# A change to a kernel

A Trainium2 kernel in raw Bass. Each change is traced through the code before it is run; then its result is given, and at the end why.

## The inputs

From the reference program:

~~~python
kernel_name = 'mk_conv_preact_d2_conv_nchw384_r2_e15f68'
~~~

The reference program's inputs, by name, type and shape:

~~~text
x: float32 [16, 192, 32, 32]
L0_conv_in_proj_w: float32 [844, 192]
L0_conv_conv_w: float32 [448, 1, 3, 3]
L0_conv_conv_b: float32 [448]
L0_conv_dt_bias: float32 [12]
L0_conv_A_log: float32 [12]
L0_conv_D: float32 [12]
L0_conv_norm_w: float32 [384]
L0_conv_norm_b: float32 [384]
L0_conv_out_proj_w: float32 [192, 384]
L1_conv_W_proj: float32 [416, 192]
L1_conv_b_proj: float32 [416]
L1_conv_A_log: float32 [192, 16]
L1_conv_D: float32 [192]
L1_conv_dt_bias: float32 [192]
L1_conv_W_out: float32 [192, 192]
L1_conv_b_out: float32 [192]
~~~

## The kernel

This version passes the check below. Parts that the changes do not touch are left out, as marked.

~~~python
from contextlib import ExitStack
import concourse.bass as bass
from concourse import mybir
ALU = mybir.AluOpType
ACT = mybir.ActivationFunctionType
F32 = mybir.dt.float32
BF16 = mybir.dt.bfloat16
AX_X = mybir.AxisListType.X
P = 128
B, C, H, W = 16, 192, 32, 32
L = H * W
Q = 128
NCH = L // Q
CB_ = C - P
# ... lines 15 to 17 left out
DI = 384
NS = 32
NH = 12
HD = 32
XM = DI // P
# ... lines 23 to 29 left out
PROJ1 = 2 * C + 2 * S1
DG = P // S1
NDG = C // DG
HALF = L // 2
CPH = HALF // Q
UNITS = 2 * NDG
SLOTS = UNITS
FILLS = 9
FILL_AT = (4, 4, 5, 5, 6, 6, 7, 8, 8)
CONV_AT = 6
TAPS = (6, 6, 6, 6, 6, 6, 5, 3, 4, 4, 4, 3, 4)
CONV_GROUPS = ((0, 0), (1, 0), (3, 0), (2, 0), (0, 1), (1, 1), (2, 1))
SSD_AT = 14
SSD_LAST = 9
# ... lines 44 to 49 stand in the diff
MID = 1
P1_TILES = (("dA", 0), ("xA", 0), ("B", 0), ("C", 0), ("xdB", 0), ("xdB", 1), ("dA", 1), ("xA", 1), ("B", 1), ("C", 1))
# ... lines 52 to 59 stand in the diff
    def at(self, n, k):
        return n * self.per_image + k
class Steps:
    def __init__(self, eng, raised, n):
        self.eng, self.raised, self.n, self.done = eng, raised, n, 0
    def __call__(self, ins):
        self.done += 1
        ins.then_inc(self.raised.sem, 1)
        self.eng.wait_ge(self.raised.sem, self.raised.at(self.n, self.done))
def build(nc, scratch, x_d, inw_d, cw_d, cb_d, dtb_d, alog0_d, d0_d, nw_d, nb_d, outw_d,
          wp_d, bp_d, alog1_d, d1_d, dtb1_d, wo_d, bo_d, out_d):
    with ExitStack() as ctx:
        def sb(name, shape, dt=F32):
            return ctx.enter_context(nc.sbuf_tensor(name, shape, dt))
        def sem(name):
            return ctx.enter_context(nc.semaphore(name))
        def sig(name, per_image):
            return Signal(sem(name), per_image)
# ... lines 78 to 84 stand in the diff
        P1_BANKS = (3, 4, 5, 6, 7, 0, 5, 6, 7, 5)
        ident = sb("ident", [P, P])
        identb = sb("identb", [P, P], BF16)
# ... lines 88 to 94 stand in the diff
        wt0a = sb("wt0a", [P, PROJ0])
        wt0b = sb("wt0b", [CB_, PROJ0])
        wo0 = sb("wo0", [P, XM, C])
        wt1a = sb("wt1a", [P, WCOLS])
        wt1b = sb("wt1b", [CB_ + 2, WCOLS])
# ... lines 100 to 107 stand in the diff
        aneg0 = sb("aneg0", [P, NH])
        dcol = sb("dcol", [P, XM])
        diagd = sb("diagd", [P, XM, P])
        nwc = sb("nwc", [P, XM])
        nbc = sb("nbc", [P, XM])
        aneg1 = sb("aneg1", [P, NDG])
        d1c = sb("d1c", [P, 2])
        boc = sb("boc", [P, 2])
# ... lines 116 to 130 left out
        bcacc = sb("bcacc", [P, HALF])
# ... lines 132 to 145 left out
        cbt = sb("cbt", [P, 2, Q])
        att = sb("att", [P, 2, NH, Q])
        xw = sb("xw", [P, 2, DI])
# ... lines 149 to 155 left out
        yzt = sb("yzt", [P, 2, XM, Q])
        x1a = [sb(f"x1a{p}", [P, L]) for p in range(2)]
        x1b = [sb(f"x1b{p}", [CB_, L]) for p in range(2)]
        xcm = [sb(f"xcm{p}", [P, 3, HALF]) for p in range(2)]
        brep = [sb(f"brep{p}", [P, L]) for p in range(2)]
        crep = [sb(f"crep{p}", [P, L]) for p in range(2)]
        delta = sb("delta", [P, 3, HALF])
# ... lines 163 to 175 stand in the diff
        s_const = sem("constants_made")
        s_pool = sem("pool_constants")
        s_wload = sem("weights_loaded")
        s_wps = sem("weight_transposed")
        s_wev = sem("weight_copied")
        s_prep = sem("weights_prepared")
# ... lines 182 to 228 left out
        p1_copied = sig("p1_copied", 10)
# ... lines 230 to 236 left out
        kept_second = sig("kept_second", 16 * 2)
        delta_read = [sig(f"delta_read{k}", 16 * UNITS // RING) for k in range(RING)]
        u_read = [sig(f"u_read{k}", 16 * UNITS // RING) for k in range(RING)]
        w_made = sig("w_made", UNITS)
        decay_ready = sig("decay_ready", UNITS)
# ... lines 242 to 254 stand in the diff
        dve_mid_steps = sig("dve_mid_steps", DVE_MID_STEPS)
        act_mid_steps = sig("act_mid_steps", ACT_MID_STEPS)
        block = ctx.enter_context(nc.Block())
        def bc(ap, shape):
            return ap.to_broadcast(shape)
        def chunk_at(s, stage):
            c, odd = divmod(s - SSD_AT - stage, 2)
# ... lines 262 to 270 left out
        nat0 = attv[:, 0:7 * C].rearrange("p (r c) -> p r c", c=C)
        nato = attv[:, 7 * C:11 * C].rearrange("p (r c) -> p r c", c=DI)
        natp = attv[:, 11 * C:15 * C].rearrange("p (r c) -> p r c", c=C)
        natw = y0[:, 0, :].rearrange("p (r c) -> p r c", c=C)
# ... lines 275 to 308 left out
        def _(sp):
            n = [0]
            def load(dst, src):
                sp.dma_start(dst, src, allow_slow_non_contiguous=True).then_inc(s_wload, 16)
                n[0] += 1
            def load_x(k):
                sp.dma_start(xa[:, :], x_d[k, 0:P, :]).then_inc(x_loaded.sem, 16)
                sp.dma_start(xb[:, :], x_d[k, P:C, :]).then_inc(x_loaded.sem, 16)
# ... lines 317 to 324 left out
            load(natw[0:CB_, 1, :], wo_d[P:C, :])
# ... lines 326 to 336 left out
            for s in range(S1):
                load(aneg1[s * DG:(s + 1) * DG, :], alog1_d.rearrange("(g d) n -> n d g", d=DG)[s, :, :])
            load(d1c[:, 0:1], d1_d[0:P].rearrange("(p a) -> p a", a=1))
            for h in range(2):
                load(d1c[h * CB_:(h + 1) * CB_, 1:2], d1_d[P:C].rearrange("(p a) -> p a", a=1))
            sp.wait_ge(s_const, 1)
            load(boc[:, 0:1], bo_d[0:P].rearrange("(p a) -> p a", a=1))
            load(boc[0:CB_, 1:2], bo_d[P:C].rearrange("(p a) -> p a", a=1))
            bp = bp_d.rearrange("(a n) -> a n", a=1)
            for d, s0, w in ((0, 0, C), (COL_D, C, P), (COL_DB, C + P, CB_)):
                load(wt1b[CB_:CB_ + 1, d:d + w], bp[:, s0:s0 + w])
            load(bbc[CB_:CB_ + 1, :], bp[:, 2 * C:2 * C + 2 * S1])
# ... lines 349 to 351 left out
            def keep(par, which, src, piece, done):
                if piece == MID:
                    for h in range(2):
                        sp.dma_start(scratch[par, which, P:C, h * HALF:(h + 1) * HALF],
                                     src[h * CB_:(h + 1) * CB_, MID, :]).then_inc(done.sem, 16)
                else:
# ... lines 358 to 364 stand in the diff
                    sp.wait_ge(scanned.sem, scanned.at(b, i - RING + 1))
                for which, (dst, read) in enumerate(((drep, delta_read), (urep, u_read))):
                    if which == 1 and i == P // DG - 1:
                        sp.wait_ge(kept_mid.sem, kept_mid.at(b, 16 * 4))
                    if which == 1 and i == NDG - 1:
                        sp.wait_ge(kept_second.sem, kept_second.at(b, 16 * 2))
                    src = scratch[par, which, g * DG:(g + 1) * DG, hf * HALF:(hf + 1) * HALF]
# ... lines 372 to 379 stand in the diff
                        for at, piece, kept in ((MID_STORE_AT, MID, kept_mid), (LAST_STORE_AT, 2, kept_second)):
                            if s == at:
                                sp.wait_ge(delta_ready.sem, delta_ready.at(b, piece + 1))
                                keep(par, 0, delta, piece, kept)
                                sp.wait_ge(u1_later.sem, u1_later.at(b, piece))
                                keep(par, 1, u1, piece, kept)
                        read_repeated(b, s, par, end)
                    if load_next and s == PRE_AT + RING:
                        sp.wait_ge(x1_ready.sem, x1_ready.at(b + 1, 2 * NCH))
                        load_x(b + 2)
                if first:
                    sp.wait_ge(u1_first.sem, u1_first.at(b + 1, 1))
                    keep(1 - par, 1, u1, 0, kept_first)
                    if scan:
                        sp.wait_ge(scanned.sem, scanned.at(b, UNITS - RING + 1))
# ... lines 395 to 397 left out
            with sp.Fori(0, (B - 4) // 2) as i:
# ... lines 399 to 404 left out
            sp.wait_ge(stored.sem, B * 32)
        @block.gpsimd
        def _(pool):
            done = [0]
            def made_before(ins):
                done[0] += 1
                ins.then_inc(s_pool, 1)
                pool.wait_ge(s_pool, done[0])
            made_before(nc.gpsimd.memset(wt1b[CB_:CB_ + 2, :], 0.0))
            nc.gpsimd.memset(boc[:, :], 0.0).then_inc(s_const, 1)
            pool.wait_ge(s_const, 1)
            made_before(nc.gpsimd.memset(xnb[CB_:CB_ + 2, :], 1.0))
            for t in (ident, identb, maskneg):
                made_before(nc.gpsimd.memset(t[:, :], 0.0))
# ... lines 419 to 424 stand in the diff
            for t in (ident, identb):
                made_before(nc.gpsimd.affine_select(out=t[:, :], in_=t[:, :], compare_op=ALU.not_equal, fill=1.0,
                                                    base=0, pattern=[[-1, P]], channel_multiplier=1))
            made_before(nc.gpsimd.affine_select(out=upper[:, :], in_=upper[:, :], compare_op=ALU.is_ge, fill=0.0,
                                                base=0, pattern=[[1, P]], channel_multiplier=-1))
            made_before(nc.gpsimd.affine_select(out=maskneg[:, :], in_=maskneg[:, :], compare_op=ALU.is_ge,
                                                fill=MASKED, base=0, pattern=[[1, P]], channel_multiplier=-1))
            for t, off in ((ga, 0), (gb, P)):
                v = t[:, :].rearrange("p (q r) -> p q r", r=GROUP)
                made_before(nc.gpsimd.affine_select(out=v, in_=v, compare_op=ALU.is_ge, fill=0.0, base=off,
                                                    pattern=[[-GROUP, 43], [0, GROUP]], channel_multiplier=1))
                made_before(nc.gpsimd.affine_select(out=v, in_=v, compare_op=ALU.is_ge, fill=0.0,
# ... lines 437 to 440 left out
            pool.wait_ge(s_prep, PREPS)
# ... lines 442 to 444 left out
            def scaled_x(n, c):
# ... lines 446 to 450 left out
                nc.gpsimd.tensor_tensor(xw[:, c % 2, :].rearrange("p (h d) -> p h d", d=HD),
                                        xtok[:, c % 2, 0:DI].rearrange("p (h d) -> p h d", d=HD),
                                        bc(wend[:, c, :].unsqueeze(2), [P, NH, HD]), ALU.mult).then_inc(xw_ready.sem, 1)
            def attention(n, c, h0, h1):
# ... lines 455 to 457 left out
                nc.gpsimd.tensor_tensor(a, a, bc(cbt[:, c % 2, :].unsqueeze(1), [P, h1 - h0, Q]),
                                        ALU.mult).then_inc(att_ready.sem, 1)
# ... lines 460 to 479 left out
            def second_half(n, s, par):
                for piece in (MID, 2):
                    if s == piece + 1:
                        pool.wait_ge(delta_ready.sem, delta_ready.at(n, piece + 1))
                        pool.wait_ge(p1_copied.sem, p1_copied.at(n, (K_MID, K_X2)[piece - 1]))
                        nc.gpsimd.tensor_tensor(u1[:, piece, :], delta[:, piece, :], xcm[par][:, piece, :], ALU.mult).then_inc(u1_later.sem, 1)
            def states_by_c(n, i, par, prev):
                hf = i // NDG
                pool.wait_ge(scanned.sem, scanned.at(n, i + 1))
                if i == 0:
                    pool.wait_ge(p1_copied.sem, p1_copied.at(n, K_C))
# ... lines 491 to 497 stand in the diff
                for s in range(SLOTS if scan or first else 2):
                    if s < 2:
                        if end:
                            states_by_c(b - 1, UNITS - 2 + s, 1 - par, False)
                    elif scan:
                        states_by_c(b, s - 2, par, end)
                    if scan:
                        second_half(b, s, par)
                    if first:
# ... lines 507 to 509 left out
        def _(act):
            nc.scalar.preload_act_table_set(EXP_LN)
            for j, (_, n, kn, outs) in enumerate(jobs):
                act.wait_ge(s_wps, j + 1)
                for dst, s, w in outs:
                    src = bank[j % 8][0:kn, s:s + w]
                    if len(dst.shape) == 3:
                        src = bc(src.unsqueeze(2), [kn, w, DG])
                    nc.scalar.copy(dst, src).then_inc(s_wev, 1)
            act.wait_ge(s_wload, 16 * NLOADS)
            for s0, d in ((0, COL_B), (S1, COL_C)):
                nc.scalar.copy(wt1b[CB_:CB_ + 1, d:d + P].rearrange("p (n d) -> p n d", d=DG),
                               bc(bbc[CB_:CB_ + 1, s0:s0 + S1].unsqueeze(2), [1, S1, DG])).then_inc(s_wev, 1)
            nc.scalar.activation(aneg0[:, :], aneg0[:, :], ACT.Exp).then_inc(s_wev, 1)
            nc.scalar.activation(aneg1[:, :], aneg1[:, :], ACT.Exp).then_inc(s_wev, 1)
            act.wait_ge(s_prep, PREPS)
            def copy_fill(n, k):
                ps = bank[FILL_BANKS[k % 3]]
                act.wait_ge(fill_ps.sem, fill_ps.at(n, k + 1))
                if k == 6:
                    ins = nc.scalar.copy(dtx[:, :, :].rearrange("p c h -> p (c h)"), ps[:, 0:NCH * NH])
                elif k == 4:
                    ins = nc.scalar.copy(bcpad[:, 1:17, 1:W + 1], ps[:, :].rearrange("p (r w) -> p r w", w=W))
                elif k == 5:
# ... lines 534 to 540 left out
            def exp_rows(n, c, r):
# ... lines 542 to 546 left out
                for k in range(HPB):
                    h = HPB * r + k
                    ins = nc.scalar.activation(att[:, c % 2, h, :], bank[ROW_BANKS[r]][:, k * Q:(k + 1) * Q], ACT.Exp,
                                               bias=ncs[:, c, h:h + 1])
                ins.then_inc(row_exp.sem, 1)
            def first_block(n, s, step, par, last, again):
# ... lines 553 to 555 left out
                if s == 10:
                    act.wait_ge(dtx_ready.sem, dtx_ready.at(n, 1))
                    step(nc.scalar.activation(dte[:, :, :], dtx[:, :, :], ACT.Abs))
                    nc.scalar.activation(dte[:, :, :], dte[:, :, :], ACT.Exp, scale=-1.0).then_inc(dte_ready.sem, 1)
                    act.wait_ge(dte_ready.sem, dte_ready.at(n, 1))
                    nc.scalar.activation(dtl[:, :, :], dte[:, :, :], ACT.Ln, bias=1.0).then_inc(dtl_ready.sem, 1)
                if s == 12:
                    act.wait_ge(csum_ready.sem, csum_ready.at(n, 1))
                    nc.scalar.activation(lndt[:, :, :], lndt[:, :, :], ACT.Ln).then_inc(lndt_ready.sem, 1)
                    nc.scalar.activation(cexp[:, :, :, :], csum[:, :, :, :], ACT.Exp).then_inc(cexp_ready.sem, 1)
                    nc.scalar.activation(wend[:, :, :], wend[:, :, :], ACT.Exp).then_inc(wexp_ready.sem, 1)
# ... lines 567 to 580 left out
                if c >= 0:
# ... lines 582 to 586 left out
                    nc.scalar.copy(xtok[:, c % 2, :], bank[B_XY][:, 0:DI + NS]).then_inc(xt_copied.sem, 1)
# ... lines 588 to 590 left out
                    nc.scalar.copy(cbt[:, c % 2, :], bank[B_CBT][:, 0:Q]).then_inc(cbt_copied.sem, 1)
# ... lines 592 to 596 left out
            def silu(n, s):
                if s in SILU_AT:
                    half = SILU_AT.index(s)
                    act.wait_ge(conv_done.sem, conv_done.at(n, (4, 7)[half]))
                    for m in range(XM):
                        v = xs[m][:, half * HALF:(half + 1) * HALF]
                        nc.scalar.activation(v, v, ACT.Silu, bias=cb[:, m:m + 1]).then_inc(silu_done.sem, 1)
                    if half == 0:
                        for h in range(2):
                            for k, dst in enumerate((bs, cs_)):
                                r = 64 * h + NS * k
                                nc.scalar.activation(dst[:, h * HALF:(h + 1) * HALF], bcacc[r:r + NS, :], ACT.Silu,
                                                     bias=cb[r:r + NS, XM:XM + 1]).then_inc(silu_done.sem, 1)
                    nc.scalar.preload_act_table_set(EXP_LN)
            def copy_projected(n, k, par, last, again):
                act.wait_ge(p1_ps.sem, p1_ps.at(n, k + 1))
                if k == 0 and last:
# ... lines 614 to 620 stand in the diff
                if what == "xdB":
                    rows_h = slice(h * CB_, (h + 1) * CB_)
                    nc.scalar.copy(xcm[par][rows_h, MID, :], ps[0:CB_, :])
                    nc.scalar.copy(delta[rows_h, MID, :], ps[CB_:P, :]).then_inc(p1_copied.sem, 1)
                else:
                    dst = {"dA": delta[:, PIECE[h], :], "xA": xcm[par][:, PIECE[h], :],
                           "B": brep[par][:, h * HALF:(h + 1) * HALF], "C": crep[par][:, h * HALF:(h + 1) * HALF]}[what]
                    nc.scalar.copy(dst, ps[:, :]).then_inc(p1_copied.sem, 1)
            def softplus_parts(n, h, step):
                cc = slice(h, h + 1)
                act.wait_ge(p1_copied.sem, p1_copied.at(n, (1, K_MID, K_D2)[h]))
                act.wait_ge(y_ps.sem, y_ps.at(n, NCH))
                step(nc.scalar.activation(sp_e[:, cc, :], delta[:, cc, :], ACT.Abs))
                nc.scalar.activation(sp_e[:, cc, :], sp_e[:, cc, :], ACT.Exp, scale=-1.0).then_inc(spe_ready.sem, 1)
                act.wait_ge(spe_ready.sem, spe_ready.at(n, h + 1))
                nc.scalar.activation(sp_l[:, cc, :], sp_e[:, cc, :], ACT.Ln, bias=1.0).then_inc(spl_ready.sem, 1)
            def second_half(n, s, par, step):
                if s == 0:
                    softplus_parts(n, MID, step)
                for k in range(K_MID, K_ALL):
                    if s == k - K_MID:
# ... lines 642 to 682 stand in the diff
                    if first:
                        first_block(b + 1, s, step, 1 - par, scan, end)
                    if scan:
# ... lines 686 to 697 stand in the diff
                    if first:
                        silu(b + 1, s)
                assert not first or step.done == ACT_STEPS, step.done
            passes(act, run)
# ... lines 702 to 714 stand in the diff
            def channel_stats(t, k, n, h):
                return nc.vector.bn_stats(st[0:n, k, h, :], t[:, h * HALF:(h + 1) * HALF])
            def channel_moments():
                nc.vector.memset(spare[:, :], 0.0)
                nc.vector.bn_aggr(mv[:, 0, :], st[:, 0, :, :].rearrange("p a s -> p (a s)")).then_inc(stats_ready.sem, 1)
                nc.vector.bn_aggr(mv[0:CB_, 1, :], st[0:CB_, 1, :, :].rearrange("p a s -> p (a s)")).then_inc(stats_ready.sem, 1)
            def group_deviation(n, g, step):
                dve.wait_ge(gmean_ps.sem, gmean_ps.at(n, g + 1))
                step(nc.vector.tensor_scalar(gm[:, :], bank[3][:, 0:2], 1.0 / GROUP, None, ALU.mult))
                step(nc.vector.tensor_tensor(gd[:, :], mv[:, :, 0], gm[:, :], ALU.subtract))
                step(nc.vector.tensor_tensor(gd[:, :], gd[:, :], gd[:, :], ALU.mult))
                nc.vector.tensor_tensor(gq[:, :], gd[:, :], mv[:, :, 1], ALU.add).then_inc(gdev_ready.sem, 1)
            def group_variance(n, g):
                dve.wait_ge(gvar_ps.sem, gvar_ps.at(n, g + 1))
                nc.vector.tensor_scalar(gv[:, :], bank[4][:, 0:2], 1.0 / GROUP, GEPS, ALU.mult, ALU.add).then_inc(gve_ready.sem, 1)
            def normalise_groups(n, g, ta, tb):
                dve.wait_ge(grstd_ready.sem, grstd_ready.at(n, g + 1))
                nc.vector.tensor_scalar(xna[:, :], ta, gm[:, 0:1], gr[:, 0:1], ALU.subtract, ALU.mult).then_inc(xn_ready.sem, 1)
                nc.vector.tensor_scalar(xnb[0:CB_, :], tb, gm[0:CB_, 1:2], gr[0:CB_, 1:2],
                                        ALU.subtract, ALU.mult).then_inc(xn_ready.sem, 1)
            def conv_tap(n, k, step):
# ... lines 736 to 739 left out
                image, acc = (cpad[m], xs[m][:, h * HALF:(h + 1) * HALF]) if m < XM else (bcpad, bcacc[:, :])
                r0 = h * H // 2 + t // 3
                accv = acc.rearrange("p (r w) -> p r w", w=W)
                win = image[:, r0:r0 + H // 2, t % 3:t % 3 + W]
                if t == 0:
                    ins = nc.vector.tensor_scalar(accv, win, cw[:, m, 0:1], None, ALU.mult)
                else:
                    ins = nc.vector.scalar_tensor_tensor(accv, win, cw[:, m, t:t + 1], accv, ALU.mult, ALU.add)
# ... lines 748 to 756 left out
            def carry_state(n, c, step):
# ... lines 758 to 763 left out
                nc.vector.tensor_tensor(state[:, :], state[:, :], bank[B_STATE][0:NS, 0:DI], ALU.add).then_inc(state_ready.sem, 1)
            def from_state(n, c):
                dve.wait_ge(inter_ps.sem, inter_ps.at(n, c))
                nc.vector.tensor_tensor(yint[:, c % 2, :].rearrange("p (h d) -> p h d", d=HD),
                                        bank[B_STATE][:, 0:DI].rearrange("p (h d) -> p h d", d=HD),
                                        bc(cexp[:, 0, c, :].unsqueeze(2), [P, NH, HD]), ALU.mult).then_inc(yint_ready.sem, 1)
            def chunk_output(n, c, step):
# ... lines 771 to 775 left out
                else:
                    dve.wait_ge(yint_ready.sem, yint_ready.at(n, c))
                    ins = nc.vector.tensor_tensor(y0[:, c % 2, :], yint[:, c % 2, :], bank[B_XY][:, 0:DI], ALU.add)
# ... lines 779 to 783 left out
                nc.vector.tensor_scalar(lve[:, c % 2:c % 2 + 1], lmv[:, c % 2, 1:2], LEPS, None, ALU.add).then_inc(lve_ready.sem, 1)
            def normalise(n, c):
                dve.wait_ge(lrs_ready.sem, lrs_ready.at(n, c + 1))
                nc.vector.tensor_scalar(y0[:, c % 2, :], y0[:, c % 2, :], lmv[:, c % 2, 0:1], lrs[:, c % 2:c % 2 + 1],
                                        ALU.subtract, ALU.mult).then_inc(ynorm_ready.sem, 1)
            def gate(n, c):
# ... lines 790 to 792 left out
                nc.vector.tensor_tensor(yz, yz, bank[B_GATE][:, 0:DI], ALU.mult).then_inc(gated.sem, 1)
            def residual(n, c, par):
                dve.wait_ge(o0_ps.sem, o0_ps.at(n, c + 1))
                t = slice(c * Q, (c + 1) * Q)
                nc.vector.tensor_tensor(x1a[par][:, t], bank[B_OUT][:, 0:Q], xa[:, t], ALU.add).then_inc(x1_ready.sem, 1)
                nc.vector.tensor_tensor(x1b[par][:, t], bank[B_OUT][0:CB_, Q:2 * Q], xb[:, t], ALU.add).then_inc(x1_ready.sem, 1)
            def first_block_soon(n, s, step, par, last, again):
# ... lines 800 to 807 left out
                if s == 9:
                    dve.wait_ge(fill_copied.sem, fill_copied.at(n, 7))
                    nc.vector.tensor_tensor(dtx[:, :, :], dtx[:, :, :], bc(dtb[:, :].unsqueeze(1), [P, NCH, NH]),
                                            ALU.add).then_inc(dtx_ready.sem, 1)
                if s == 11:
                    dve.wait_ge(dtl_ready.sem, dtl_ready.at(n, 1))
                    step(softplus(dtx[:, :, :], dte[:, :, :], dtl[:, :, :], dtu[:, :, :], dt0[:, :, :], step))
                    nc.vector.tensor_tensor(da0[:, :, :], dt0[:, :, :], bc(aneg0[:, :].unsqueeze(1), [P, NCH, NH]),
                                            ALU.mult).then_inc(da_ready.sem, 1)
# ... lines 817 to 822 left out
                if s == 13:
# ... lines 824 to 826 left out
                    nc.vector.tensor_tensor(wend[:, :, :], wend[:, :, :], dt0[:, :, :], ALU.mult).then_inc(wend_ready.sem, 1)
# ... lines 828 to 853 left out
            def first_block_later(n, s, step, par, again):
# ... lines 855 to 865 left out
                if c in (CPH - 1, NCH - 1):
                    h = c // CPH
                    dve.wait_ge(x1_ready.sem, x1_ready.at(n, 2 * (c + 1)))
                    channel_stats(x1a[par], 0, P, h)
                    ins = channel_stats(x1b[par], 1, CB_, h)
# ... lines 871 to 875 left out
                if s == PRE_AT + 7:
                    dve.wait_ge(delta_ready.sem, delta_ready.at(n, 1))
                    dve.wait_ge(p1_copied.sem, p1_copied.at(n, K_XA))
                    nc.vector.tensor_tensor(u1[:, 0, :], delta[:, 0, :], xcm[par][:, 0, :], ALU.mult).then_inc(u1_first.sem, 1)
            def softplus_piece(n, h, step):
                cc = slice(h, h + 1)
# ... lines 882 to 884 left out
            def inputs(b, i, par):
                hf = i // NDG
                if i == 0:
                    dve.wait_ge(p1_copied.sem, p1_copied.at(b, K_B))
                if i == NDG:
                    dve.wait_ge(p1_copied.sem, p1_copied.at(b, 10))
                read = u_read[i % RING]
                dve.wait_ge(read.sem, read.at(b, 16 * (i // RING + 1)))
                w = urep[:, i % RING, :]
                nc.vector.tensor_tensor(w, w, brep[par][:, hf * HALF:(hf + 1) * HALF], ALU.mult).then_inc(w_made.sem, 1)
            def scan_unit(n, i, prev):
                hf, g = i // NDG, i % NDG
                dve.wait_ge(decay_ready.sem, decay_ready.at(n, i + 1))
                dve.wait_ge(w_made.sem, w_made.at(n, i + 1))
                if i >= HRING or prev:
                    dve.wait_ge(hc_ready.sem, hc_ready.at(n, i - HRING + 1))
                    if HRING <= i < NDG + HRING:
# ... lines 902 to 913 stand in the diff
                        if end:
                            scan_unit(b - 1, UNITS - 1, False)
                    elif scan:
                        scan_unit(b, s - 1, end)
                    if scan:
                        inputs(b, s, par)
                        for piece in (MID, 2):
                            if s == piece:
                                softplus_piece(b, piece, mid_step)
                    if first:
                        first_block_later(b + 1, s, step, 1 - par, end)
                assert not first or step.done == DVE_STEPS, step.done
            passes(dve, run)
        @block.tensor
        def _(pe):
            pe.wait_ge(s_const, 2)
            pe.wait_ge(s_wload, 16 * NLOADS)
            for j, (src, n, kn, outs) in enumerate(jobs):
                if j >= 8:
                    pe.wait_ge(s_wev, copies[j - 8])
                nc.tensor.transpose(bank[j % 8][0:kn, 0:n], src, ident[0:n, 0:n]).then_inc(s_wps, 1)
            pe.wait_ge(s_prep, PREPS)
            pe.wait_ge(s_wev, copies[-1] + 2)
            def mm(out, lhsT, rhs, start, stop):
                return nc.tensor.matmul(out, lhsT, rhs, start=start, stop=stop, skip_group_check=True)
            def group_sum(out, stats):
                for m in range(2):
                    mm(out[:, m:m + 1], ga[:, m * P:(m + 1) * P], stats[0], True, False)
                    ins = mm(out[:, m:m + 1], gb[:, m * P:(m + 1) * P], stats[1], False, True)
# ... lines 943 to 974 left out
            def rows(n, c, r):
# ... lines 976 to 980 left out
                mm(ps[:, :].rearrange("p (h q) -> p h q", q=Q), identb[:, :],
                   bc(maskneg[:, :].unsqueeze(1), [P, HPB, Q]), False, True).then_inc(row_ps.sem, 1)
            def transposed_x(n, c):
# ... lines 984 to 990 left out
                nc.tensor.transpose(bank[B_XY][:, DI:DI + NS], bs[:, t], ident[0:NS, 0:NS]).then_inc(xt_ps.sem, 1)
            def b_by_c(n, c):
# ... lines 993 to 997 left out
                mm(bank[B_CBT][:, 0:Q], bs[:, t], cs_[:, t], True, True).then_inc(cb_ps.sem, 1)
            def own_state(n, c):
# ... lines 1000 to 1002 left out
                mm(bank[B_STATE][0:NS, 0:DI], xtok[:, c % 2, DI:DI + NS], xw[:, c % 2, :], True, True).then_inc(state_ps.sem, 1)
            def from_state(n, c):
                pe.wait_ge(state_ready.sem, state_ready.at(n, c))
                mm(bank[B_STATE][:, 0:DI], cs_[:, c * Q:(c + 1) * Q], state[:, :], True, True).then_inc(inter_ps.sem, 1)
# ... lines 1007 to 1047 left out
            def first_block(n, s, again):
                if s == 1:
                    if again is not None:
                        pe.wait_ge(p1_copied.sem, p1_copied.at(n - 1, K_MID))
# ... lines 1052 to 1054 left out
                for k, at in enumerate(FILL_AT):
                    if s == at:
                        if k == 0 and again is not None:
                            pe.wait_ge(p1_copied.sem, p1_copied.at(n - 1, 10))
                        fill(n, k)
                if s == 11:
# ... lines 1061 to 1063 left out
                    mm(bank[B_CSUM][:, 0:w], upper[:, :], da0[:, :, :].rearrange("p c h -> p (c h)"), True, True)
                    mm(bank[B_CSUM][:, w:2 * w], ones[:, :], da0[:, :, :].rearrange("p c h -> p (c h)"), True, True).then_inc(cs_ps.sem, 1)
# ... lines 1066 to 1094 left out
                    group_variances(n, 1)
                for k in range(len(P1_AT)):
                    if s == PRE_AT + P1_AT[k]:
                        if k == 0:
                            pe.wait_ge(xn_ready.sem, xn_ready.at(n, 4))
# ... lines 1100 to 1106 stand in the diff
                o = bank[P1_BANKS[k]]
                c0 = {"xA": 0, "xdB": P, "dA": COL_D, "B": COL_B, "C": COL_C}[what]
                t = slice(h * HALF, (h + 1) * HALF)
                mm(o[:, :], wt1a[:, c0:c0 + P], xna[:, t], True, False)
                mm(o[:, :], wt1b[:, c0:c0 + P], xnb[:, t], False, True).then_inc(p1_ps.sem, 1)
            def second_half(n, s):
                if s == 0:
                    pe.wait_ge(p1_copied.sem, p1_copied.at(n, K_C))
                    project(n, K_D2)
                if s == 1:
                    pe.wait_ge(p1_copied.sem, p1_copied.at(n, K_MID))
                    project(n, K_X2)
# ... lines 1119 to 1181 stand in the diff
                        finish(b, s, 0, par)
                        second_half(b, s)
                    if first:
                        first_block(b + 1, s, end if scan else None)
# ... lines 1186 to 1192 stand in the diff
ACT_MID_STEPS = 2
FILL_TILES = {0: (0, 0), 1: (0, 1), 2: (1, 0), 3: (1, 1), 7: (2, 0), 8: (2, 1)}
SILU_AT = (12, 19)
TINY = 1.1754944e-38
_INS = [("x", (B, C, L)), ("L0_conv_in_proj_w", (PROJ0, C)), ("L0_conv_conv_w", (CONVD, 9)),
        ("L0_conv_conv_b", (CONVD,)), ("L0_conv_dt_bias", (NH,)), ("L0_conv_A_log", (NH,)),
        ("L0_conv_D", (NH,)), ("L0_conv_norm_w", (DI,)), ("L0_conv_norm_b", (DI,)),
        ("L0_conv_out_proj_w", (C, DI)), ("L1_conv_W_proj", (PROJ1, C)), ("L1_conv_b_proj", (PROJ1,)),
        ("L1_conv_A_log", (C, S1)), ("L1_conv_D", (C,)), ("L1_conv_dt_bias", (C,)),
        ("L1_conv_W_out", (C, C)), ("L1_conv_b_out", (C,))]
def kernel(**inputs):
# ... lines 1204 to 1213 left out
    args.append(nc.dram_tensor("out_0_dram", (B, C, L), _mybir.dt.float32, kind="ExternalOutput").ap())
    scratch = nc.dram_tensor("scratch", (2, 2, C, L), _mybir.dt.float32, kind="Internal").ap()
    build(nc, scratch, *args)
    r = _run(nc, [arrays], core_ids=[0])
    return r.results[0]["out_0_dram"].reshape(B, C, H, W)
~~~

## The check

Each version is built for the chip and then run in the instruction-level simulator with its race detector on. The run must end, and the outputs must be finite and agree with the reference within bounds. A version can fail by a data race, a semaphore race, a deadlock, NaN or inf, wrong values, a read of memory that it has not written, or a refusal by the build. The simulator fills memory that was never written with NaN and refuses most reads of bytes that still belong to an earlier tile.

## Change 1, to the kernel above

~~~diff
--- before.py
+++ after.py
@@ -44,6 +44,7 @@
 PRE_AT = SSD_AT + 2 * (NCH - 1) + SSD_LAST
 P1_AT = (4, 4, 5, 6, 8, 9, 10)
 END_AT = (37, 10)
+END_STEPS = 4
 COL_DB, COL_D, COL_B, COL_C = C, 2 * P, 2 * C, 2 * C + P
 WCOLS = 2 * C + 2 * P
 PIECE = (0, 2)
@@ -52,8 +53,19 @@
 K_XA, K_B, K_C, K_MID, K_D2, K_X2 = 2, 3, 4, 6, 7, 8
 K_ALL = len(P1_TILES)
 MID_STORE_AT, LAST_STORE_AT = 6, 8
-RING, HRING, CRING, YQ = 4, 3, 3, 2
-YG = NDG // YQ
+RING, HRING, CRING = 4, 3, 7
+BATCH = 4
+BATCHES = UNITS // BATCH
+HALF_BATCHES = NDG // BATCH
+WIDE_BATCHES = P // DG // BATCH
+SELW = 4 * DG
+def unit(i):
+    p = i % NDG
+    if p < P // DG:
+        strip, q = p % BATCH, p // BATCH
+        return strip * 4 + q, strip, q
+    strip, q = (p - P // DG) % 2, (p - P // DG) // 2
+    return P // DG + strip * 4 + q, strip, q
 class Signal:
     def __init__(self, sem, per_image):
         self.sem, self.per_image = sem, per_image
@@ -78,7 +90,7 @@
         bank = [ctx.enter_context(nc.psum_tensor(f"bank{i}", [P, 512], F32)) for i in range(8)]
         B_GATE, B_OUT, B_YSUM = 0, 1, 2
         B_XY, B_CBT, B_STATE = 3, 4, 5
-        B_YT, B_LAST = (6, 0), (7, 1)
+        B_LAST = ((6, 7), (0, 1))
         FILL_BANKS = (3, 4, 5)
         B_CSUM = 3
         ROW_BANKS = (6, 6, 7)
@@ -88,7 +100,7 @@
         upper = sb("upper", [P, P])
         ones = sb("ones", [P, P])
         maskneg = sb("maskneg", [P, P], BF16)
-        sel = sb("sel", [P, DG])
+        sel = sb("sel", [P, 2 * SELW - DG])
         ga = sb("ga", [P, 43 * GROUP])
         gb = sb("gb", [CB_, 43 * GROUP])
         neghalf = sb("neghalf", [P, 2])
@@ -100,8 +112,8 @@
         bbc = sb("bbc", [CB_ + 1, 2 * S1])
         wo1a = sb("wo1a", [P, C])
         wo1b = sb("wo1b", [P, C])
-        wod1a = sb("wod1a", [P, C])
-        wod1b = sb("wod1b", [P, C])
+        diag1a = sb("diag1a", [P, P])
+        diag1b = sb("diag1b", [P, CB_])
         cw = sb("cw", [P, XM + 1, 9])
         cb = sb("cb", [P, XM + 1])
         dtb = sb("dtb", [P, NH])
@@ -163,13 +175,11 @@
         u1 = sb("u1", [P, 3, HALF])
         drep = sb("drep", [P, RING, HALF])
         urep = sb("urep", [P, RING, HALF])
-        decay = sb("decay", [P, 2, HALF])
         hst = sb("hst", [P, HRING, HALF])
         carry = sb("carry", [P, NDG])
         hc = sb("hc", [P, CRING, HALF])
-        y1 = sb("y1", [P, NCH, C])
-        y1ta = xw[:, 0, 0:2 * Q].rearrange("p (k q) -> p k q", q=Q)
-        y1tb = xw[:, 1, 0:2 * Q].rearrange("p (k q) -> p k q", q=Q)
+        y1a = sb("y1a", [P, HALF])
+        y1b = sb("y1b", [P, HALF])
         attv = att[:, :, :, :].rearrange("p a h q -> p (a h q)")
         sp_e = attv[:, 0:3 * HALF].rearrange("p (c d) -> p c d", d=HALF)
         sp_l = attv[:, 3 * HALF:6 * HALF].rearrange("p (c d) -> p c d", d=HALF)
@@ -242,13 +252,11 @@
         scanned = sig("scanned", UNITS)
         carried = sig("carried", NDG)
         hc_ready = sig("hc_ready", UNITS)
-        y_sum_ps = sig("y_sum_ps", UNITS)
-        y1_copied = sig("y1_copied", 2 * YQ)
-        y1t_ps = sig("y1t_ps", NCH)
-        y1t_copied = sig("y1t_copied", NCH)
-        x1_ps = sig("x1_ps", NCH)
-        o1_ps = sig("o1_ps", NCH)
-        out_ready = sig("out_ready", NCH)
+        y_sum_ps = sig("y_sum_ps", BATCHES)
+        y1_copied = sig("y1_copied", 4)
+        x1_ps = sig("x1_ps", 4)
+        o1_ps = sig("o1_ps", 4)
+        out_ready = sig("out_ready", 4)
         stored = sig("stored", 32)
         dve_steps = sig("dve_steps", DVE_STEPS)
         act_steps = sig("act_steps", ACT_STEPS)
@@ -358,7 +366,7 @@
                     h = piece // 2
                     sp.dma_start(scratch[par, which, 0:P, h * HALF:(h + 1) * HALF], src[:, piece, :]).then_inc(done.sem, 16)
             def read_repeated(b, i, par, prev):
-                hf, g = i // NDG, i % NDG
+                hf, g = i // NDG, unit(i)[0]
                 if i == 0:
                     sp.wait_ge(kept_first.sem, kept_first.at(b, 16 * 2))
                 elif i >= RING or prev:
@@ -372,8 +380,8 @@
                     sp.dma_start(dst[:, i % RING, :], bc(src.unsqueeze(0), [S1, DG, HALF])).then_inc(read[i % RING].sem, 16)
             def traffic(b, par, scan, end, first, load_next):
                 for s in range(SLOTS):
-                    if end and s == END_AT[1] + CPH + RING + 1:
-                        sp.wait_ge(out_ready.sem, out_ready.at(b - 1, NCH))
+                    if end and s == END_AT[1] + END_STEPS + RING + 1:
+                        sp.wait_ge(out_ready.sem, out_ready.at(b - 1, 4))
                         sp.dma_start(out_d[b - 1, 0:P, :], x1a[1 - par][:, :]).then_inc(stored.sem, 16)
                         sp.dma_start(out_d[b - 1, P:C, :], x1b[1 - par][:, :]).then_inc(stored.sem, 16)
                     if scan:
@@ -419,6 +427,7 @@
             for t in (upper, ones, ga, gb):
                 made_before(nc.gpsimd.memset(t[:, :], 1.0))
             made_before(nc.gpsimd.memset(neghalf[:, :], -0.5))
+            made_before(nc.gpsimd.memset(sel[:, :], 0.0))
             made_before(nc.gpsimd.memset(mv[:, :, :], 0.0))
             for t in cpad + [bcpad]:
                 made_before(nc.gpsimd.memset(t[:, :, :], 0.0))
@@ -491,7 +500,7 @@
                 if i == NDG:
                     pool.wait_ge(p1_copied.sem, p1_copied.at(n, 10))
                 if i >= CRING or prev:
-                    pool.wait_ge(y_sum_ps.sem, y_sum_ps.at(n, i - CRING + 1))
+                    pool.wait_ge(y_sum_ps.sem, y_sum_ps.at(n, (i - CRING) // BATCH + 1))
                 nc.gpsimd.tensor_tensor(hc[:, i % CRING, :], hst[:, i % HRING, :], crep[par][:, hf * HALF:(hf + 1) * HALF],
                                         ALU.mult).then_inc(hc_ready.sem, 1)
             def run(b, par, scan, end, first):
@@ -614,7 +623,7 @@
                     act.wait_ge(kept_mid.sem, kept_mid.at(n - 1, 16 * 4))
                     act.wait_ge(kept_second.sem, kept_second.at(n - 1, 16 * 2))
                 if k == 0 and again:
-                    act.wait_ge(y1t_copied.sem, y1t_copied.at(n - 2, NCH))
+                    act.wait_ge(y_sum_ps.sem, y_sum_ps.at(n - 2, BATCHES))
                     act.wait_ge(hc_ready.sem, hc_ready.at(n - 2, UNITS))
                 what, h = P1_TILES[k]
                 ps = bank[P1_BANKS[k]]
@@ -642,41 +651,33 @@
                         copy_projected(n, k, par, False, False)
                 if s == 1:
                     softplus_parts(n, 2, step)
-            def copy_y(n, q, prev):
-                hf, k = q // YQ, q % YQ
-                act.wait_ge(y_sum_ps.sem, y_sum_ps.at(n, YG * (q + 1)))
-                if q == 0 and prev:
-                    act.wait_ge(y1t_ps.sem, y1t_ps.at(n - 1, NCH))
-                nc.scalar.copy(y1[:, CPH * hf:CPH * (hf + 1), k * YG * DG:(k + 1) * YG * DG],
-                               bank[B_YSUM][:, 0:CPH * YG * DG].rearrange("p (c d) -> p c d", d=YG * DG)).then_inc(y1_copied.sem, 1)
+            def copy_wide(n, hf):
+                act.wait_ge(y_sum_ps.sem, y_sum_ps.at(n, HALF_BATCHES * hf + WIDE_BATCHES))
+                nc.scalar.copy(y1a[:, :], bank[B_YSUM][:, :]).then_inc(y1_copied.sem, 1)
+            def copy_rest(n, hf):
+                r = slice(hf * CB_, (hf + 1) * CB_)
+                act.wait_ge(y_sum_ps.sem, y_sum_ps.at(n, HALF_BATCHES * (hf + 1)))
+                nc.scalar.copy(y1b[r, :], bank[B_YSUM][r, :]).then_inc(y1_copied.sem, 1)
             def finish(n, s, h, par):
                 j = s - END_AT[h]
-                r = slice(h * CB_, (h + 1) * CB_)
-                if 0 <= j < CPH:
-                    k = CPH * h + j
-                    act.wait_ge(y1t_ps.sem, y1t_ps.at(n, k + 1))
-                    if k >= 2:
-                        act.wait_ge(o1_ps.sem, o1_ps.at(n, k - 1))
-                    nc.scalar.copy(y1ta[:, k % 2, :], bank[B_YT[h]][:, 0:Q])
-                    nc.scalar.copy(y1tb[r, k % 2, :], bank[B_YT[h]][r, Q:2 * Q]).then_inc(y1t_copied.sem, 1)
-                if 1 <= j <= CPH:
-                    k = CPH * h + j - 1
-                    act.wait_ge(o1_ps.sem, o1_ps.at(n, k + 1))
-                    t = slice(k * Q, (k + 1) * Q)
-                    nc.scalar.activation(x1a[par][:, t], bank[B_LAST[h]][:, 0:Q], ACT.Identity, bias=boc[:, 0:1])
-                    nc.scalar.activation(x1b[par][:, t], bank[B_LAST[h]][0:CB_, Q:2 * Q], ACT.Identity,
+                t = slice(h * HALF, (h + 1) * HALF)
+                if j == 1:
+                    act.wait_ge(o1_ps.sem, o1_ps.at(n, 2 * h + 1))
+                    nc.scalar.activation(x1a[par][:, t], bank[B_LAST[h][0]][:, :], ACT.Identity,
+                                         bias=boc[:, 0:1]).then_inc(out_ready.sem, 1)
+                if j == 3:
+                    act.wait_ge(o1_ps.sem, o1_ps.at(n, 2 * h + 2))
+                    nc.scalar.activation(x1b[par][:, t], bank[B_LAST[h][1]][0:CB_, :], ACT.Identity,
                                          bias=boc[0:CB_, 1:2]).then_inc(out_ready.sem, 1)
             def run(b, par, scan, end, first):
                 step = Steps(act, act_steps, b + 1)
                 mid_step = Steps(act, act_mid_steps, b)
-                for s in range(SLOTS if scan or first else END_AT[1] + CPH + 1):
+                for s in range(SLOTS if scan or first else END_AT[1] + END_STEPS):
                     if scan:
                         read = delta_read[s % RING]
                         act.wait_ge(read.sem, read.at(b, 16 * (s // RING + 1)))
-                        if s >= 2 or end:
-                            act.wait_ge(scanned.sem, scanned.at(b, s - 1))
-                        g = s % NDG
-                        nc.scalar.activation(decay[:, s % 2, :], drep[:, s % RING, :], ACT.Exp,
+                        g = unit(s)[0]
+                        nc.scalar.activation(drep[:, s % RING, :], drep[:, s % RING, :], ACT.Exp,
                                              scale=aneg1[:, g:g + 1]).then_inc(decay_ready.sem, 1)
                     if scan:
                         second_half(b, s, par, mid_step)
@@ -686,12 +687,14 @@
                         if 2 <= s < NDG + 2:
                             act.wait_ge(scanned.sem, scanned.at(b, s - 1))
                             nc.scalar.copy(carry[:, s - 2:s - 1], hst[:, (s - 2) % HRING, HALF - 1:HALF]).then_inc(carried.sem, 1)
-                        for q in range(2 * YQ - 1):
-                            if s == YG * (q + 1) + 2:
-                                copy_y(b, q, end)
+                        for hf in range(2):
+                            if s == hf * NDG + BATCH * WIDE_BATCHES + 2:
+                                copy_wide(b, hf)
+                        if s == NDG + 2:
+                            copy_rest(b, 0)
                     if end:
                         if s == 2:
-                            copy_y(b - 1, 2 * YQ - 1, False)
+                            copy_rest(b - 1, 1)
                         finish(b - 1, s, 1, 1 - par)
                     if scan:
                         finish(b, s, 0, par)
@@ -702,13 +705,15 @@
         @block.vector
         def _(dve):
             dve.wait_ge(s_const, 2)
-            nc.vector.tensor_reduce(sel[:, :], ident[:, :].rearrange("p (n d) -> p d n", d=DG), AX_X, ALU.add).then_inc(s_prep, 1)
+            nc.vector.tensor_reduce(sel[:, SELW - DG:SELW], ident[:, :].rearrange("p (n d) -> p d n", d=DG), AX_X, ALU.add).then_inc(s_prep, 1)
             dve.wait_ge(s_wload, 16 * NLOADS)
             for m in range(XM):
                 nc.vector.tensor_scalar(diagd[:, m, :], ident[:, :], dcol[:, m:m + 1], None, ALU.mult).then_inc(s_prep, 1)
             dve.wait_ge(s_wev, copies[-1] + 4)
-            nc.vector.tensor_scalar(wod1a[:, :], wo1a[:, :], d1c[:, 0:1], None, ALU.mult).then_inc(s_prep, 1)
-            nc.vector.tensor_scalar(wod1b[:, :], wo1b[:, :], d1c[:, 1:2], None, ALU.mult).then_inc(s_prep, 1)
+            nc.vector.tensor_scalar(diag1a[:, :], ident[:, :], d1c[:, 0:1], None, ALU.mult).then_inc(s_prep, 1)
+            for h in range(2):
+                r = slice(h * CB_, (h + 1) * CB_)
+                nc.vector.tensor_scalar(diag1b[r, :], ident[r, r], d1c[r, 1:2], None, ALU.mult).then_inc(s_prep, 1)
             nc.vector.tensor_scalar(aneg0[:, :], aneg0[:, :], -1.0, None, ALU.mult).then_inc(s_prep, 1)
             nc.vector.tensor_scalar(aneg1[:, :], aneg1[:, :], -1.0, None, ALU.mult).then_inc(s_prep, 1)
             dve.wait_ge(s_prep, PREPS)
@@ -902,12 +907,12 @@
                         dve.wait_ge(carried.sem, carried.at(n, i - HRING + 1))
                 if hf:
                     dve.wait_ge(carried.sem, carried.at(n, g + 1))
-                nc.vector.tensor_tensor_scan(hst[:, i % HRING, :], decay[:, i % 2, :], urep[:, i % RING, :],
+                nc.vector.tensor_tensor_scan(hst[:, i % HRING, :], drep[:, i % RING, :], urep[:, i % RING, :],
                                              carry[:, g:g + 1] if hf else 0.0, ALU.mult, ALU.add).then_inc(scanned.sem, 1)
             def run(b, par, scan, end, first):
                 step = Steps(dve, dve_steps, b + 1)
                 mid_step = Steps(dve, dve_mid_steps, b)
-                for s in range(SLOTS if scan or first else END_AT[1] + CPH + 1):
+                for s in range(SLOTS if scan or first else END_AT[1] + END_STEPS):
                     if first:
                         first_block_soon(b + 1, s, step, 1 - par, scan, end)
                     if s == 0:
@@ -1100,7 +1105,7 @@
                         if k == K_MID:
                             pe.wait_ge(p1_copied.sem, p1_copied.at(n, K_B))
                         if k == 3 and again is not None:
-                            pe.wait_ge(out_ready.sem, out_ready.at(n - 1, CPH))
+                            pe.wait_ge(out_ready.sem, out_ready.at(n - 1, 2))
                         project(n, k)
             def project(n, k):
                 what, h = P1_TILES[k]
@@ -1119,63 +1124,58 @@
                 if s == 2:
                     pe.wait_ge(p1_copied.sem, p1_copied.at(n, K_D2))
                     project(n, K_X2 + 1)
-            def sum_states(n, i, prev):
-                g = i % YG
-                if g == 0:
-                    q = i // YG
-                    if q:
-                        pe.wait_ge(y1_copied.sem, y1_copied.at(n, q))
-                    elif prev:
-                        pe.wait_ge(y1_copied.sem, y1_copied.at(n - 1, 2 * YQ))
-                pe.wait_ge(hc_ready.sem, hc_ready.at(n, i + 1))
-                for c in range(CPH):
-                    o = c * YG * DG + g * DG
-                    ins = mm(bank[B_YSUM][:, o:o + DG], hc[:, i % CRING, c * Q:(c + 1) * Q], sel[:, :], True, True)
+            def sum_states(n, k, par, prev):
+                hf, kk = k // HALF_BATCHES, k % HALF_BATCHES
+                r = slice(hf * CB_, (hf + 1) * CB_)
+                if kk in (0, WIDE_BATCHES):
+                    done = 2 * hf + (kk > 0)
+                    if done or prev:
+                        pe.wait_ge(y1_copied.sem, y1_copied.at(n, done))
+                if kk == 0:
+                    pe.wait_ge(p1_copied.sem, p1_copied.at(n, (K_XA, K_X2 + 1)[hf]))
+                if kk == WIDE_BATCHES:
+                    pe.wait_ge(p1_copied.sem, p1_copied.at(n, (K_MID - 1, K_MID)[hf]))
+                pe.wait_ge(hc_ready.sem, hc_ready.at(n, BATCH * (k + 1)))
+                for i in range(BATCH * k, BATCH * (k + 1)):
+                    _, strip, q = unit(i)
+                    r0 = 32 * strip if kk < WIDE_BATCHES else hf * CB_ + 32 * strip
+                    ins = mm(bank[B_YSUM][r0:r0 + 32, :], sel[:, SELW - DG - DG * q:2 * SELW - DG - DG * q],
+                             hc[:, i % CRING, :], q == 0, False)
+                if kk == WIDE_BATCHES - 1:
+                    ins = mm(bank[B_YSUM][:, :], diag1a[:, :], xcm[par][:, PIECE[hf], :], False, True)
+                if kk == HALF_BATCHES - 1:
+                    ins = mm(bank[B_YSUM][r, :], diag1b[r, :], xcm[par][r, MID, :], False, True)
                 ins.then_inc(y_sum_ps.sem, 1)
             def finish(n, s, h, par):
                 j = s - END_AT[h]
+                if not 0 <= j < END_STEPS:
+                    return
                 r = slice(h * CB_, (h + 1) * CB_)
-                if 0 <= j < CPH:
-                    k = CPH * h + j
-                    if j == 0:
-                        pe.wait_ge(y1_copied.sem, y1_copied.at(n, YQ * (h + 1)))
-                    if k >= 1:
-                        pe.wait_ge(y1t_copied.sem, y1t_copied.at(n, k))
-                    nc.tensor.transpose(bank[B_YT[h]][:, 0:P], y1[:, k, 0:P], ident[:, :])
-                    mm(bank[B_YT[h]][r, Q:2 * Q], y1[:, k, P:C], ident[:, :], True, True).then_inc(y1t_ps.sem, 1)
-                if 1 <= j <= CPH:
-                    k = CPH * h + j - 1
-                    pe.wait_ge(y1t_copied.sem, y1t_copied.at(n, k + 1))
-                    if k >= 1:
-                        pe.wait_ge(out_ready.sem, out_ready.at(n, k))
-                    t = slice((j - 1) * Q, j * Q)
-                    tt = slice(k * Q, (k + 1) * Q)
-                    tiles = [(bank[B_LAST[h]][0:w, m * Q:(m + 1) * Q], slice(m * P, m * P + w)) for m, w in enumerate((P, CB_))]
-                    for (o, c), x1 in zip(tiles, (x1a, x1b)):
-                        w = c.stop - c.start
-                        ins = mm(o, ident[0:w, 0:w], x1[par][:, tt], w == P, False)
-                    ins.then_inc(x1_ps.sem, 1)
-                    for o, c in tiles:
-                        mm(o, wod1a[:, c], xcm[par][:, PIECE[h], t], False, False)
-                        mm(o, wo1a[:, c], y1ta[:, k % 2, :], False, False)
-                    pe.wait_ge(x1_ps.sem, x1_ps.at(n, k + 1))
-                    for o, c in tiles:
-                        mm(o, wod1b[r, c], xcm[par][r, MID, t], False, False)
-                        ins = mm(o, wo1b[r, c], y1tb[r, k % 2, :], False, True)
-                    ins.then_inc(o1_ps.sem, 1)
+                t = slice(h * HALF, (h + 1) * HALF)
+                m, late = divmod(j, 2)
+                w, x1 = (P, CB_)[m], (x1a, x1b)[m]
+                c = slice(m * P, m * P + w)
+                o = bank[B_LAST[h][m]][0:w, :]
+                if not late:
+                    mm(o, ident[0:w, 0:w], x1[par][:, t], True, False).then_inc(x1_ps.sem, 1)
+                else:
+                    pe.wait_ge(x1_ps.sem, x1_ps.at(n, 2 * h + m + 1))
+                    pe.wait_ge(y1_copied.sem, y1_copied.at(n, 2 * (h + 1)))
+                    mm(o, wo1a[:, c], y1a[:, :], False, False)
+                    mm(o, wo1b[r, c], y1b[r, :], False, True).then_inc(o1_ps.sem, 1)
             def run(b, par, scan, end, first):
-                for s in range(SLOTS if scan or first else END_AT[1] + CPH + 1):
-                    if s < 3:
+                for s in range(SLOTS if scan or first else END_AT[1] + END_STEPS):
+                    if s == 2:
                         if end:
-                            sum_states(b - 1, UNITS - 3 + s, False)
-                    elif scan:
-                        sum_states(b, s - 3, end)
+                            sum_states(b - 1, BATCHES - 1, 1 - par, False)
+                    elif scan and s > 2 and (s - 2) % BATCH == 0:
+                        sum_states(b, (s - 2) // BATCH - 1, par, end)
                     if end:
                         if scan and s == END_AT[1]:
                             pe.wait_ge(p1_copied.sem, p1_copied.at(b, 10))
                         finish(b - 1, s, 1, 1 - par)
                         if s == SSD_AT + 5:
-                            pe.wait_ge(out_ready.sem, out_ready.at(b - 1, NCH))
+                            pe.wait_ge(out_ready.sem, out_ready.at(b - 1, 4))
                     if scan:
                         if first and s == END_AT[0]:
                             pe.wait_ge(row_exp.sem, row_exp.at(b + 1, NRB * NCH))
@@ -1186,7 +1186,7 @@
             passes(pe, run)
 EXP_LN = "natural_log_exp_and_others"
 NLOADS = 57
-PREPS = 8
+PREPS = 9
 DVE_STEPS = 95
 ACT_STEPS = 2
 DVE_MID_STEPS = 6
~~~

### Trace

1. Hunks in order.
- Constants: `END_STEPS = 4`, `CRING` 3 to 7, `BATCH = 4`, batch counts, `SELW`, `unit(i)`.
- Banks: `B_YT` goes, `B_LAST = ((6, 7), (0, 1))`.
- Buffers: `sel` widened, `wod1a/b` replaced by `diag1a/b`, `decay`, `y1`, `y1ta`, `y1tb` removed, `y1a/y1b` added.
- Semaphores: `y_sum_ps` per batch, `y1_copied`, `x1_ps`, `o1_ps`, `out_ready` 4 per image, `y1t_*` removed.
- SP: group order by `unit`, output store waits for 4.
- Pool: memset of `sel`, `hc` reuse wait by batch.
- ACT: decay in place in `drep`, `copy_wide`, `copy_rest`, `finish` by half.
- DVE: preparation of `sel`/`diag1*`, scan reads `drep`.
- PE: `sum_states` per batch, new `finish`. `PREPS = 9`.

2. Sizes. `sum_states` writes 32 rows with an lhsT of `SELW` columns, so `DG = 8`. Then NDG = 24, UNITS = 48, BATCHES = 12, HALF_BATCHES = 6, WIDE_BATCHES = 4. SBUF: removed 4096 + 6144 + 1536 = 11776 bytes, added 8192 + 192 + 4096 + 768 = 13248, net +1472. The total is left out, so no sum can be formed.

3. `unit`. p = 0..15 gives g = 4*(p%4) + p//4, p = 16..23 gives g = 16 + 4*strip + q. Each is a permutation inside its own region. The SP wait for `kept_mid` at i = 15 still precedes the first g >= 16, at i = 16. `carry` is indexed by position on both ACT and DVE, with the same permutation in both halves, so it matches. `aneg1` uses g from `unit`.

4. Decay in place. Is `drep` refilled while a scan reads it? SP waits `scanned.at(b, i - RING + 1)`, the completed scan of unit i-4, and that scan waited `decay_ready`. For a following image, i = 1 gives unit 45 of the previous image, and 45 % 4 = 1; i = 0 is covered by `scanned.at(b, UNITS - RING + 1)`. The removed ACT wait guarded only `decay`, so this is ordered.

5. Selector. The slice starts at 24 - 8q and is 32 wide; the identity block sits at columns 24..31, so it lands at local 8q..8q+7. Maximum end is 56 = 2*32 - 8. Strips start at partitions 0/32/64/96, each a separate quadrant, with `start` at q == 0. The Trainium skill's PSUM page says a first_mm clears bits over the bank and the quadrants written, so one strip does not clear another. The diagonal matmuls then accumulate onto set bits. The rest part writes 64 rows at `hf * CB_`, two strips, each started once.

6. `bank[2]` reuse. Batch 4 waits `y1_copied` 1, batch 6 waits 2, batch 10 waits 3, the next image's batch 0 waits `at(n, 0)`, meaning all four. ACT raises these by `copy_wide` at s = 18 and 42 and `copy_rest` at s = 26 and the next pass's s = 2. The counts agree.

7. `y1a`, `y1b`, banks 6, 7, 0, 1. Copy at s = 42 overwrites `y1a` after ACT waited `o1_ps` 2 at s = 40. Projection tile 3 (bank 6) waits `out_ready` 2. At s = 10 PE waits `p1_copied` 10 before banks 0 and 1; at s = 19 it waits `out_ready` 4. These hold.

8. Preparations: `sel` 1, `diagd` 3, `diag1a` 1, `diag1b` 2, `aneg` 2, total 9 = `PREPS`. Operands of `diag1b` all start at the same partition (`r`).

9. `hc` within an image. Pool writes slot i % 7 after `y_sum_ps.at(n, (i - CRING) // BATCH + 1)`. For i = 7: 0 + 1 = 1, batch 0 holds unit 0. For i = 20: 13//4 + 1 = 4, batch 3 holds unit 13. For i = 47: 40//4 + 1 = 11, batch 10 holds unit 40. Deadlock question: unit 4k+3 needs batch k-1 only, so batch k can always be fed.

10. `hc` across images. The slot index restarts with each image, and 48 % 7 = 6, not 0. Previous users of slots 0..5 are units 42..47; slot 6 was last used by unit 41. The waits with `prev`:
- i = 0: (-7)//4 + 1 = -1, batches 0..10 done, units up to 43. Slot 0 held unit 42: covered.
- i = 1: (-6)//4 + 1 = -1. Slot 1 held unit 43: covered.
- i = 2: (-5)//4 + 1 = -2 + 1 = -1. Slot 2 held unit 44 (44 % 7 = 2), which belongs to batch 11: not covered.
- i = 3: (-4)//4 + 1 = 0, all 12 batches: covered from here.

11. Does something else order the batch 11 read of `hc[:, 2, :]` before Pool's unit 2? In a pass with `first`, PE issues group sums after `s == 2`'s batch, and DVE waits for them in `first_block_soon`; those lines are partly left out. The final scan pass (image 15) has no next image, so `first` is false and that path vanishes, while `end` is true.

12. Chain in that pass. Pool unit 2 at s = 4 waits `scanned.at(15, 3)`. DVE scan of unit 2 waits `decay_ready` 3, `w_made` 3 and `hc_ready.at(n, 0)`. ACT's third decay is the first instruction of its slot 2, ahead of `copy_rest(b - 1, 1)`, the ACT instruction that waits for batch 11. Earlier ACT waits need `p1_ps` 7 and 8, and PE issues tile 7 in its slot 0. Pool's `second_half` at s = 3 waits `p1_copied` 8 (ACT slot 1) and `delta_ready` 3 (DVE slot 2, fed by `softplus_parts(n, 2)` at ACT slot 1). PE issues batch 11 at slot 2, after tiles 7 and 8. None of these waits follows batch 11.

13. Reverse direction: batch 11 waits `hc_ready.at(14, 48)`, raised by Pool at s = 3, just before Pool reaches image 15's unit 2 at s = 4. Pool runs unit 2 without waiting for PE's batch 11. The read of slot 2 for unit 44 and the write for unit 2 are unordered.

14. Correction to step 13: unit 47 of the earlier image is issued at Pool s = 1 (`UNITS - 2 + s`), units 0 and 1 at s = 2 and 3. Only two Pool operations separate the signal from the overwriting one; the race remains.

15. Weighing. Accumulation, bank handover and counts close. The one open place is `hc` slot 2 at an image boundary, where a ring of 7 does not divide 48 units and the wait falls one batch short. It is not tied to a value outcome: even when timing lets PE finish first, no wait orders the two accesses. The forecast is a data race on `hc` between Pool and PE.

Verdict before the run: it fails with a data race (chance of passing: 7 in 100).

### Result

The version failed with a data race.

~~~text
RaceCondition: Single-core race (core 0)
WRITE(hc) without proper synchronization with prior op READ(hc) which is PE instruction #8788, but this WRITE is only synchronized with PE instructions through #8785.
Prior Instruction I-12522 :  PE Matmult wait:S[hc_ready]>=720 out=[dt.float32@bank2_set+32768:[[512, 32], [1, 512]]] in=[dt.float32@hc_set+1024:[[3584, 128], [1, 512]], dt.float32@sel_set+8:[[56, 128], [1, 32]]] start_tensor_calc=False stop_tensor_calc=False tile_size=(128, 32) tile_position=(0, 64) 
Current Instruction I-2719 :  PL TensorTensor wait:S[y_sum_ps]>=179 out=[dt.float32@hc_set+1024:[[3584, 128], [1, 512]]] in=[dt.float32@hst_set+1024:[[1536, 128], [1, 512]], dt.float32@crep1_set:[[1024, 128], [1, 512]]] op=AluOpType.mult  update:S[hc_ready]++1
~~~

## Trying a fix

Step 10 found it. `y_sum_ps>=179` is 15 * 12 - 1, batch 10 of image 14; `hc_ready>=720` is 15 * 48, its batch 11. `hc_set+1024` is slot 2, left by unit 44 and overwritten by image 15's unit 2. The wait must count batch 11 for units 2 to 5.

~~~diff
--- before.py
+++ after.py
@@ -501,5 +501,6 @@
                     pool.wait_ge(p1_copied.sem, p1_copied.at(n, 10))
                 if i >= CRING or prev:
-                    pool.wait_ge(y_sum_ps.sem, y_sum_ps.at(n, (i - CRING) // BATCH + 1))
+                    last = i - CRING if i >= CRING else i + (UNITS - 1 - i) // CRING * CRING - UNITS
+                    pool.wait_ge(y_sum_ps.sem, y_sum_ps.at(n, last // BATCH + 1))
                 nc.gpsimd.tensor_tensor(hc[:, i % CRING, :], hst[:, i % HRING, :], crep[par][:, hf * HALF:(hf + 1) * HALF],
                                         ALU.mult).then_inc(hc_ready.sem, 1)
~~~

For units 0 to 6 `last` is -6, -5, -4, -3, -2, -1, -7, so the counts are -1, -1, 0, 0, 0, 0, -1, matching units 42 to 47 and 41. From unit 7 nothing changes. The longer wait at unit 2 needs batch 11, whose `hc_ready` wait Pool has already met at s = 1, so a new deadlock is unlikely. No space or semaphore total moves. The remaining risk is a second fault that the race hid, such as wrong values. Chance of passing: 88 in 100.

The patched version passed the check.

The pass confirms that a wait for batch 11 at unit 2 orders the reuse of `hc` slot 2, and that no second fault stopped this check; the patched version was not run on a chip. It cures the fault: each boundary wait names the batch of the slot's true last user. `CRING = 7` and the batches stay. Unit 2 may no longer overlap batch 11. Unit 6 now waits one batch less at that point, untested alone.

## Why change 1 failed

The deciding rule, from the code and the message, is that a write must be ordered, by a wait or a chain of waits, after the last read of its slot on another engine. The original kernel had `CRING` 3, which divides 48, and `y_sum_ps` counted per unit, so `i - CRING` named the slot's last user at a boundary too.

A chip is exposed as well: the Trainium skill's architecture page says engines order themselves only through semaphores. No chip was run, so wrong output there is not shown.

The trace in hindsight. Step 10 decided it, and the runs confirm its slot, its unit 44 and its wait of -1.

Step 13 is false in "raised by Pool at s = 3": unit 47 is issued at s = 1, as step 14 corrects.

Step 14 is false in "Only two Pool operations separate": unit 0, the `MID` product, unit 1 and the piece 2 product make four.

Step 11 rested on left-out lines for passes with `first`. The result names image 15, the pass without `first`, as step 12 traced; that the old wait left earlier boundaries ordered is likely but not shown. The patched version waits for batch 11 there too. The budget left open in step 2 is settled, since the build gave a program.

To carry over. When a ring's depth or its release signal's granularity changes, compute the reuse wait for the first units after an image boundary, and check whether the depth divides the units per image if the slot index restarts there.
